# A change to a kernel

A Trainium2 kernel in raw Bass. Each change is traced through the code before it is run; then its result is given, and at the end why.

## The inputs

The reference program's inputs, by name, type and shape:

~~~text
L0_attn_x: float32 [4, 512, 256]
L0_attn_Wx: float32 [512, 256]
L0_attn_Wz: float32 [512, 256]
L0_attn_WB: float32 [8192, 256]
L0_attn_WC: float32 [8192, 256]
L0_attn_Wdt: float32 [64, 256]
L0_attn_Wlam: float32 [64, 256]
L0_attn_Wth: float32 [4096, 256]
L0_attn_A_log: float32 [64]
L0_attn_Bn_w: float32 [128]
L0_attn_Cn_w: float32 [128]
L0_attn_B_bias: float32 [64, 128]
L0_attn_C_bias: float32 [64, 128]
L0_attn_Wout: float32 [256, 512]
L0_ffn_Wr: float32 [64, 256]
L0_ffn_Wg: float32 [64, 256, 96]
L0_ffn_Wu: float32 [64, 256, 96]
L0_ffn_Wd: float32 [64, 96, 256]
~~~

## The kernel

This version passes the check below. Parts that the changes do not touch are left out, as marked.

~~~python
from contextlib import ExitStack
import numpy as np
import concourse.bass as bass
from concourse import mybir
F32 = mybir.dt.float32
F32R = mybir.dt.float32r
ALU = mybir.AluOpType
ACT = mybir.ActivationFunctionType
AX_X = mybir.AxisListType.X
P = 128
BATCH, SEQ, D = 4, 512, 256
SG = 2
KD = D // P
NE, NI, TOPK = 64, 96, 8
GE = 4
GT = GE * NI // P
NG = NE // GE
GW = 3 * GT * D
PIECE = GW // GT
NT = NG * GT
TT = SEQ // P
RT = SG * TT
NU = NT * SG
LAG = SG
NH, HP, NS = 64, 8, 128
NP = NH // 2
CL = 64
NC = SEQ // CL
DIN = NH * HP
KI = DIN // P
UN = 4
PW = 2 * HP
ROWW = 2 * SEQ + NC
BCW, THW = 4 * KD * P, KD * P
EPS_LN, EPS_NORM = 1e-5, 1e-6
MAGIC = 12582912.0
TWO_PI = 6.283185
class Signal:
    def __init__(self, every, ctx, nc, name, ahead=0, unit=1):
        self.sem, self.first, self.unit = ctx.enter_context(nc.semaphore(name)), 1 + ahead, unit
        every.append(self)
    def at(self, n):
        return n * self.unit + self.first
def split_matmul(e, dst, pairs, start, stop):
    n, c, ins = len(pairs) * 3, 0, None
    for (ah, al), (mh, ml) in pairs:
        for a, m in ((ah, mh), (al, mh), (ah, ml)):
            ins = e.matmul(dst, a, m, start=start and c == 0, stop=stop and c == n - 1,
                           skip_group_check=not (start and stop))
            c += 1
    return ins
def build(nc, x_in, w_ffn, w_router, w_bc, w_th, w_x, w_z, w_dtl, w_dth, a_log, w_out, bias_in, norm_w_in,
          sel_ffn_in, ident_in, cst_in, out):
    with ExitStack() as ctx:
        signals = []
        def ev(name, ahead=0):
            return Signal(signals, ctx, nc, name, ahead)
        def arr(name):
            return Signal(signals, ctx, nc, name, unit=16)
        def sb_in(c):
            return lambda name, shape, dt=F32: c.enter_context(nc.sbuf_tensor(name, shape, dt))
        bank = [ctx.enter_context(nc.psum_tensor(f"bank{i}", [P, SEQ], F32)) for i in range(8)]
# ... lines 63 to 73 left out
        CST = {}
# ... lines 75 to 102 left out
        comb_dram = nc.dram_tensor("comb_dram", [NE, 2, SG, SEQ], F32R, kind="Internal").ap().bitcast(F32)
# ... lines 104 to 106 left out
        rot = [sb(f"rot{i}", [P, 4, SEQ]) for i in range(2)]
# ... lines 108 to 118 left out
        st = sb("st", [P, 32 * NC])
        ysb = sb("ysb", [P, TT, DIN])
        decay_t = sb("decay_t", [P, NC, NP, 2])
        rows = sb("rows", [P, ROWW], F32R)
        rrow = sb("rrow", [P, 4, SEQ], F32R)
# ... lines 124 to 136 left out
        one, cum = sb("one", [P, 1]), sb("cum", [P, SEQ])
        ones = one[:, :].to_broadcast([P, SEQ])
        ytmp = cum[0:CL, :]
        afr, rnd = ths, turns
        dth = rot[0][0:NH, 0, :]
        alpha = rot[0][0:NH, 1, :]
        alpha0 = rot[0][0:NH, 2, :]
        dect = rot[0][0:NH, 3, :]
        hrow = rot[1][0:NH, 0:3, :].rearrange("p a b -> p (a b)")[:, 0:ROWW]
        dtk = tmp[:, 0, :].rearrange("p (s t n) -> p s t n", s=2, t=TT)
        lamk = tmp[:, 1, :].rearrange("p (s t n) -> p s t n", s=2, t=TT)
# ... lines 148 to 153 left out
        silu_z = [sqt[:, 0, :], sqt[:, 1, :], sqs[:, 0, :], sqs[:, 1, :]]
        gated = rot[1]
        row_dram = nc.dram_tensor("row_dram", [NP, 4, ROWW], F32R, kind="Internal").ap().bitcast(F32)
        rr_dram = [nc.dram_tensor(f"rr_dram{i}", [2, 8, SEQ], F32R, kind="Internal").ap().bitcast(F32) for i in range(2)]
# ... lines 158 to 170 left out
        PHASES = 2 + SG
        e_xo = ev("e_xo")
        def end_phase(e, n):
            e.drain().then_inc(e_phase.sem, 1)
            e.wait_ge(e_phase.sem, e_phase.at(5 * (n + 1)))
            e.nop(nofuse=True)
        def stream(s):
            if isinstance(s, int):
                return lambda k: xs[:, s, k, :]
            return lambda k: xs[:, bass.ds(s, 1), k, :].rearrange("p a t -> p (a t)")
        e_rb = ev("e_rb")
        LN_TILES = [(xc, sq, xn, xh, xl, std, rstd, bank[2], bank[3]),
# ... lines 183 to 221 left out
        def layernorm_act(e, r, streams, between, split=False):
# ... lines 223 to 229 left out
            between()
            if not split:
                return
            for r, x, xc, sq, xn, h, l, std, rstd, mb, vb in runs:
# ... lines 234 to 237 left out
        def router_pe(e, s, r):
            e.wait_ge(e_xn.sem, e_xn.at(KD * (r + 1)))
            x = (xn, xn1)[s]
            for t in range(TT):
                for k in range(KD):
                    ins = e.matmul(lgb[:, (s * TT + t) * NE:(s * TT + t + 1) * NE], x[:, k, t * P:(t + 1) * P], wr_sb[:, k, :],
                                   start=k == 0, stop=k == KD - 1)
            ins.then_inc(e_lg.sem, 1)
        def comb_pe(e, f):
            e.wait_ge(e_comb.sem, e_comb.at(f + 1))
            e.nop(nofuse=True)
            for s in range(SG):
                for t in range(TT):
                    ins = e.transpose(ctb[s][0:NE, t * P:(t + 1) * P], comb[:, s * TT + t, :], ident[:, :])
            ins.then_inc(e_ct.sem, 1)
        CHAIN = 6
        def router_dve(e, f):
            n = [0]
            def step(ins):
                ins.then_inc(e_chain.sem, 1)
                n[0] += 1
                e.wait_ge(e_chain.sem, e_chain.at(f * CHAIN + n[0]))
                e.nop(nofuse=True)
# ... lines 261 to 278 left out
        def comb_dve(e, f):
            e.wait_ge(e_ch.sem, e_ch.at(f + 1))
            for s in range(SG):
                ins = e.tensor_tensor(comb_l[:, s, :], ctb[s][0:NE, :], comb_h[:, s, :].bitcast(F32), ALU.subtract)
            ins.then_inc(e_cl.sem, 1)
        def router_act(e, f):
            e.wait_ge(e_sub.sem, e_sub.at(f + 1))
            e.activation(ex[:, :, :], lg[:, :, :], ACT.Exp).then_inc(e_ex.sem, 1)
        def comb_act(e, f):
            e.wait_ge(e_ct.sem, e_ct.at(f + 1))
            for s in range(SG):
                ins = e.activation(comb_h[:, s, :], ctb[s][0:NE, :], ACT.Copy)
            ins.then_inc(e_ch.sem, 1)
        def router_sp(e, f):
            e.wait_ge(e_ch.sem, e_ch.at(f + 1))
            e.nop(nofuse=True)
            e.dma_start(comb_dram[:, 0], comb_h[:, :, :].bitcast(F32)).then_inc(a_combw.sem, 16)
            e.wait_ge(e_cl.sem, e_cl.at(f + 1))
            e.nop(nofuse=True)
            e.dma_start(comb_dram[:, 1], comb_l[:, :, :].bitcast(F32)).then_inc(a_combw.sem, 16)
            e.wait_ge(a_combw.sem, a_combw.at(2 * (f + 1)))
            e.nop(nofuse=True)
        DOWNS = NU + LAG
        SPLITS = NG * GT
# ... lines 303 to 306 left out
        def each_group(e, f, body):
            for g in range(2):
                body(g, f * NG + g, 0, True, False)
            with e.Fori(1, NG // 2 - 1) as it:
                for g in range(2):
                    body(g, f * NG + it * 2 + g, it, False, False)
            for g in range(2):
                body(g, f * NG + NG - 2 + g, NG // 2 - 1, False, True)
# ... lines 315 to 317 left out
        def ffn_pe(e, f):
            def down(i, s):
                for m in range(KD):
                    ins = split_matmul(e, acc(s, m)[:, :],
                                       [((wd(w_hi[i // GT], i % GT, m), wd(w_lo[i // GT], i % GT, m)),
                                         (h_hi[hslot(i, s)][:, :], h_lo[hslot(i, s)][:, :]))], False, False)
                ins.then_inc(e_down.sem, 1)
            def group(g, G, it, first, last):
                def gate_up(i, s):
                    u = (G * GT + i) * SG + s
                    x = [(xhs[s][:, k, :], xls[s][:, k, :]) for k in range(KD)]
                    e.wait_ge(e_h.sem, e_h.at(u + 1 - 2))
                    split_matmul(e, gate_bank[s][:, :],
                                          [((wg(w_hi[g], k, i), wg(w_lo[g], k, i)), x[k]) for k in range(KD)], True, True).then_inc(e_g.sem, 1)
                    e.wait_ge(e_h1.sem, e_h1.at(u + 1 - 2))
                    split_matmul(e, up_bank[s][:, :],
                                          [((wu(w_hi[g], k, i), wu(w_lo[g], k, i)), x[k]) for k in range(KD)], True, True).then_inc(e_u.sem, 1)
                for i in range(GT):
                    if i == 0:
                        e.wait_ge(e_wP.sem, e_wP.at(GT * G + 2))
                    if i == 1:
                        e.wait_ge(e_wP.sem, e_wP.at(GT * G + 3))
                    start = first and g == 0 and i == 0
                    if start:
                        for s in range(SG):
# ... lines 343 to 350 left out
                    for s in range(SG):
                        u = (G * GT + i) * SG + s
                        if not start:
                            gate_up(i, s)
                        if i == 0 and s == 0:
                            e.wait_ge(a_comb[g].sem, a_comb[g].at(f * (NG // 2) + it + 1))
                        e.wait_ge(e_silu.sem, e_silu.at(u + 1))
                        e.matmul(gate_bank[s][:, :], sel[:, i, :], comb_rows[g][:, s, :], start=True, stop=True).then_inc(e_cb.sem, 1)
                        if not start:
                            e.wait_ge(e_hl.sem, e_hl.at(u + 1 - LAG))
                            down((g * GT + i - 1) % (2 * GT), s)
# ... lines 362 to 365 left out
        def ffn_start_act(e, f):
            e.wait_ge(a_wraw[0].sem, a_wraw[0].at(f * (NG // 2) + 1))
            for i in range(GT):
                e.activation(piece(w_hi[0], i), piece(w_raw[0], i), ACT.Copy).then_inc(e_wA.sem, 1)
        def ffn_act(e, f):
            def silu(u, s):
                e.wait_ge(e_g.sem, e_g.at(u + 1))
                e.wait_ge(e_h1.sem, e_h1.at(u + 1 - 2))
                e.activation(sg[s][:, :], gate_bank[s][:, :], ACT.Silu).then_inc(e_silu.sem, 1)
            def group(g, G, it, first, last):
                for i in range(GT):
                    for s in range(SG):
                        u = (G * GT + i) * SG + s
                        if first and g == 0 and i == 0:
                            if s == 0:
                                silu(u, 0)
# ... lines 382 to 387 left out
                        e.activation(h_hi[hslot(i, s)][:, :], hf[s][:, :], ACT.Copy).then_inc(e_hh.sem, 1)
                        if s or (last and g):
                            continue
                        nx = 1 - g
# ... lines 392 to 398 left out
        def ffn_pool(e, f):
            def lo(s, i):
                e.tensor_tensor(piece(w_lo[s], i), piece(w_raw[s], i), piece(w_hi[s], i).bitcast(F32), ALU.subtract).then_inc(e_wP.sem, 1)
            for i in range(GT):
                e.wait_ge(e_wA.sem, e_wA.at(f * SPLITS + i + 1))
                lo(0, i)
            def group(g, G, it, first, last):
                if not (last and g):
                    for i in range(GT):
                        e.wait_ge(e_wA.sem, e_wA.at(GT * (G + 1) + i + 1))
                        lo(1 - g, i)
            each_group(e, f, group)
        def ffn_start_dve(e, f):
            for m in range(KD):
                e.memset(wd(w_hi[1], GT - 1, m).bitcast(F32), 0.0)
                e.memset(wd(w_lo[1], GT - 1, m).bitcast(F32), 0.0)
            for sl in range(3 - LAG, 3):
                e.memset(h_hi[sl][:, :].bitcast(F32), 0.0)
                ins = e.memset(h_lo[sl][:, :].bitcast(F32), 0.0)
            ins.then_inc(e_hz.sem, 1)
        def ffn_dve(e, f):
            def group(g, G, it, first, last):
                for i in range(GT):
                    for s in range(SG):
# ... lines 423 to 425 left out
                        e.tensor_tensor(h1[s][:, :], sg[s][:, :], up_bank[s][:, :], ALU.mult).then_inc(e_h1.sem, 1)
                        if first and g == 0 and i == 0 and s == 0:
                            comb_dve(e, f)
                        e.wait_ge(e_cb.sem, e_cb.at(u + 1))
# ... lines 430 to 440 left out
        def ffn_load_sp(e, f):
            for g in range(2):
                e.dma_start(w_raw[g][:, :], w_ffn[g]).then_inc(a_wraw[g].sem, 16)
        def ffn_sp(e, f):
            def group(g, G, it, first, last):
                e.wait_ge(e_cb.sem, e_cb.at(SG * GT * (G - 1)))
                n = it * 2 + g
                src = comb_dram[n * GE:(n + 1) * GE] if isinstance(n, int) else comb_dram[bass.ds(n * GE, GE), :, :, :]
                e.dma_start(comb_rows[g][:, :, :].bitcast(F32), src.rearrange("n h s t -> (n h) s t")).then_inc(a_comb[g].sem, 16)
                if not last:
                    e.wait_ge(e_wP.sem, e_wP.at(GT * (G + 1)))
                    e.dma_start(w_raw[g][:, :], w_ffn[bass.ds(n + 2, 1), :, :].rearrange("a p c -> (a p) c")).then_inc(a_wraw[g].sem, 16)
            each_group(e, f, group)
        ffn_streams = [stream(s) for s in range(SG)]
        def ffn_begin_pe(e, f, r):
            layernorm_pe(e, r, ffn_streams)
            for s in range(SG):
                router_pe(e, s, r + s)
            e.wait_ge(e_xl.sem, e_xl.at(KD * SG * (f + 1)))
        def ffn_begin_act(e, f, r):
            layernorm_act(e, r, ffn_streams, lambda: ffn_start_act(e, f), True)
        def ffn_begin_dve(e, f, r):
            layernorm_dve(e, r, ffn_streams, lambda: ffn_start_dve(e, f), f)
# ... lines 464 to 467 left out
        e_th, e_dtb, e_ths, e_tu, e_cum = ev("e_th", 1), ev("e_dtb"), ev("e_ths"), ev("e_tu"), ev("e_cum")
        e_rnd, e_nfr, e_afr, e_cs = ev("e_rnd"), ev("e_nfr"), ev("e_afr"), ev("e_cs")
        e_rB, e_rC, e_aB, e_xb, e_xcc = ev("e_rB"), ev("e_rC", 2), ev("e_aB"), ev("e_xb"), ev("e_xcc")
        e_t, e_R, e_D, e_xw, e_xp = ev("e_t", 6), ev("e_R"), ev("e_D"), ev("e_xw"), ev("e_xp")
# ... lines 472 to 476 left out
        W = [bank[4], bank[5], bank[6], bank[7]]
        XBANK = [bank[0], bank[1]]
        SSB, YB = bank[2], bank[3]
        pair_w = lambda w, i, k: w[:, (i * KD + k) * P:(i * KD + k + 1) * P]
        xn_k = [xn[:, k, 0:SEQ] for k in range(KD)]
        y4 = lambda a: a.rearrange("p (k h d) -> p k h d", k=NC, h=2 * UN)
        xbanks = [bank[3], W[3], W[0], W[1]]
        def prep_pe(e, b, r):
            def inner(t):
                for k in range(KD):
                    ins = e.matmul(xbanks[t][:, :], xn[:, k, t * P:(t + 1) * P], wx_sb[:, k, :], start=k == 0, stop=k == KD - 1)
                ins.then_inc(e_p2.sem, 1)
# ... lines 489 to 507 left out
            e.nop(nofuse=True)
            for k in range(NC):
                ins = e.matmul(W[2][CL:P, k * CL:(k + 1) * CL], dect[:, k * CL:(k + 1) * CL], ident[0:NH, 0:NH],
                               start=True, stop=True)
            ins.then_inc(e_p5.sem, 1)
            A_pe(e, b * NP + 2, 2, b * (NP // 2) + 2)
        def prep_act(e, b):
# ... lines 515 to 541 left out
            e.wait_ge(e_p5.sem, e_p5.at(b + 1))
            src = W[2][CL:P, :].rearrange("p (k a q) -> p k q a", k=NC, a=2)
            e.activation(decay_t[CL:P, :, :, :], src, ACT.Copy).then_inc(e_p3.sem, 1)
        PREP_STEPS = 10
        e_pd, e_pu, e_p6 = ev("e_pd"), ev("e_pu"), ev("e_p6")
        sp_e, sp_u, sp_l = rot[1][:, 0:2, :], rot[1][:, 2:4, :], btr
        hm, tm = (lambda a: a[0:NH, 0, :]), (lambda a: a[:, 1, :])
        tok = lambda a, s: a[:, 1, (s - 1) * TT * NH:s * TT * NH].rearrange("p (t n) -> p t n", t=TT)
        steps_of = lambda s: W[1 + s][:, :].rearrange("p (t n) -> p t n", t=TT)[:, :, 0:NH]
        tail_of = lambda s: W[1 + s][:, :].rearrange("p (t n) -> p t n", t=TT)[:, :, NH:]
        def prep_dve(e, b):
            n = [0]
            def step(ins):
                ins.then_inc(e_pd.sem, 1)
                n[0] += 1
                e.wait_ge(e_pd.sem, e_pd.at(b * PREP_STEPS + n[0]))
            starts = lambda a: a.rearrange("p (k c) -> p k c", k=NC)[:, :, 0:1]
            e.memset(st_in[:, :], 0.0)
            e.memset(one[:, :], 1.0)
# ... lines 561 to 583 left out
            e.memset(hrow[:, 2 * SEQ:2 * SEQ + 1], 0.0)
            ends = dect.rearrange("p (k c) -> p k c", k=NC)[:, 0:NC - 1, CL - 1]
            e.tensor_copy(hrow[:, 2 * SEQ + 1:ROWW], ends).then_inc(e_p4.sem, 1)
            e.wait_ge(e_p3.sem, e_p3.at(3 * b + 2))
# ... lines 588 to 602 left out
        def attn_load_sp(e, b):
            for s in range(2):
                e.dma_start(th_raw[s][:, :], w_th[s]).then_inc(a_th[s].sem, 16)
                e.dma_start(wb_raw[s][:, :], w_bc[s]).then_inc(a_wb[s].sem, 16)
            for dst, src in ((wx_sb, w_x), (wdtl_sb, w_dtl), (wdth_sb, w_dth),
                             (bias, bias_in), (norm_w, norm_w_in), (neg_a, a_log)):
                e.dma_start(dst[:], src).then_inc(a_aw.sem, 16)
        def early_sp(e, b):
            for i in range(2):
                e.wait_ge(e_pj.sem, e_pj.at(4 * (b * NP + 1 + i)))
                e.nop(nofuse=True)
                e.dma_start(wb_raw[i][:, :], w_bc[2 + i]).then_inc(a_wb[i].sem, 16)
        def prep_sp(e, b):
            for hl, src, evt in ((0, hrow_hi, (e_p3, 3 * b + 2)), (1, hrow_lo, (e_p4b, b + 1))):
# ... lines 617 to 619 left out
                for a in range(2):
                    r = slice(a * NP, (a + 1) * NP)
                    e.dma_start(row_dram[:, 2 * a + hl, 0:SEQ], src[r, 0:SEQ]).then_inc(a_roww.sem, 16)
                    e.dma_start(row_dram[:, 2 * a + hl, 2 * SEQ:ROWW], src[r, 2 * SEQ:ROWW]).then_inc(a_roww.sem, 16)
# ... lines 624 to 631 left out
        def T_pe(e, m, j, cnt):
            e.wait_ge(a_th[j % 2].sem, a_th[j % 2].at(cnt))
            e.wait_ge(e_bt.sem, e_bt.at(2 * (m - 2)))
            for k in range(KD):
                ins = e.matmul(W[2][:, :], pair_w(th_raw[j % 2], 0, k), xn_k[k], start=k == 0, stop=k == KD - 1)
            ins.then_inc(e_th.sem, 1)
            e.wait_ge(e_H.sem, e_H.at(m - 2))
            r = slice(32 * (j % 4), 32 * (j % 4) + 4)
            e.matmul(W[3][:, :], row_sel[r, :], rows[r, 0:SEQ], start=True, stop=True).then_inc(e_dtb.sem, 1)
        def T_dve1(e, m, j):
            e.wait_ge(e_ths.sem, e_ths.at(m + 1))
            e.wait_ge(e_dtb.sem, e_dtb.at(m + 1))
            e.wait_ge(e_nfr.sem, e_nfr.at(m))
            e.tensor_tensor(turns[:, :], ths[:, :], W[3][:, :], ALU.mult).then_inc(e_tu.sem, 1)
            e.wait_ge(e_tu.sem, e_tu.at(m + 1))
            e.tensor_tensor_scan(cum[:, :], ones, turns[:, :], 0.0, ALU.mult, ALU.add).then_inc(e_cum.sem, 1)
        def T_dve2(e, m, j):
            e.wait_ge(e_rnd.sem, e_rnd.at(m + 1))
            e.wait_ge(e_cs.sem, e_cs.at(m))
            e.wait_ge(e_cum.sem, e_cum.at(m + 1))
            e.scalar_tensor_tensor(nfr[:, :], rnd[:, :], MAGIC, cum[:, :], ALU.subtract, ALU.subtract).then_inc(e_nfr.sem, 1)
        def T_act1(e, m, j):
            e.wait_ge(e_th.sem, e_th.at(m + 1))
            e.wait_ge(e_tu.sem, e_tu.at(m))
            e.wait_ge(e_cs.sem, e_cs.at(m))
            e.activation(ths[:, :], W[2][:, :], ACT.Copy, scale=float(1 / (2 * np.pi))).then_inc(e_ths.sem, 1)
        def T_act2(e, m, j):
            e.wait_ge(e_cum.sem, e_cum.at(m + 1))
            e.wait_ge(e_nfr.sem, e_nfr.at(m))
            e.activation(rnd[:, :], cum[:, :], ACT.Identity, bias=magic[:, 0:1]).then_inc(e_rnd.sem, 1)
        def T_act3(e, m, j):
            e.wait_ge(e_nfr.sem, e_nfr.at(m + 1))
            e.wait_ge(e_t.sem, e_t.at(2 * (m - 1)))
            e.activation(afr[:, :], nfr[:, :], ACT.Abs).then_inc(e_afr.sem, 1)
            e.activation(sn[j % 2][:, :], nfr[:, :], ACT.Sin, scale=-TWO_PI)
            e.wait_ge(e_afr.sem, e_afr.at(m + 1))
            e.activation(cs[j % 2][:, :], afr[:, :], ACT.Sin, scale=-TWO_PI, bias=half_pi[:, 0:1]).then_inc(e_cs.sem, 1)
        def A_pe(e, m, j, cnt, parts=range(4)):
            if parts[0] == 0:
                e.wait_ge(a_wb[j % 2].sem, a_wb[j % 2].at(cnt))
            for i in parts:
                e.wait_ge(e_X.sem, e_X.at(4 * m + i - 1))
                for k in range(KD):
                    ins = e.matmul(XBANK[i % 2][:, :], pair_w(wb_raw[j % 2], i, k), xn_k[k], start=k == 0, stop=k == KD - 1)
                ins.then_inc(e_pj.sem, 1)
        def ss_pe(e, m, j):
            if j % 2 == 0:
                e.wait_ge(e_sr.sem, e_sr.at(m // 2 if isinstance(m, int) else m >> 1))
            for ty in range(2):
                e.wait_ge(e_sqs.sem, e_sqs.at(2 * m + ty + 1))
                c = (j % 2) * 2 + ty
                e.matmul(SSB[:, :], one_hot[:, 6 - 2 * c:6 - 2 * c + P], sqs[:, ty, :],
                         start=c == 0, stop=c == 3, skip_group_check=True).then_inc(e_ssm.sem, 1)
        def A_act(e, m, j, parts=range(4)):
            if parts[0] == 0:
                e.wait_ge(e_t.sem, e_t.at(2 * (m - 3)))
            for i in parts:
                e.wait_ge(e_pj.sem, e_pj.at(4 * m + i + 1))
                e.activation(xbc[j % 4][:, i, :], XBANK[i % 2][:, :], ACT.Copy)
                if i % 2 == 0:
                    e.wait_ge(e_sqs.sem, e_sqs.at(2 * m + i // 2))
                e.activation(sqt[:, i % 2, :], XBANK[i % 2][:, :], ACT.Square).then_inc(e_X.sem, 1)
        def A_pool(e, m, types=range(2)):
            for ty in types:
                e.wait_ge(e_X.sem, e_X.at(4 * m + 2 * ty + 2))
                e.wait_ge(e_ssm.sem, e_ssm.at(2 * (m - 1) + ty + 1))
                e.tensor_tensor(sqs[:, ty, :], sqt[:, 0, :], sqt[:, 1, :], ALU.add).then_inc(e_sqs.sem, 1)
        def R_act(e, gm):
            e.wait_ge(e_ssm.sem, e_ssm.at(4 * (gm + 1)))
            e.wait_ge(a_r1.sem, a_r1.at(gm))
            e.activation(stdr, SSB[0:8, :], ACT.Sqrt, scale=1.0 / NS, bias=eps_nm[0:8, 0:1]).then_inc(e_sr.sem, 1)
        def R_dve(e, gm):
            e.wait_ge(a_r1.sem, a_r1.at(gm + 1))
            e.wait_ge(a_r2.sem, a_r2.at(2 * gm))
            e.reciprocal(rc[:, :], rc_in[:, :]).then_inc(e_rc.sem, 1)
            e.wait_ge(e_rc.sem, e_rc.at(2 * gm + 1))
            e.tensor_copy(rc_hi[:, :], rc[:, :]).then_inc(e_rc.sem, 1)
            e.wait_ge(e_rc.sem, e_rc.at(2 * gm + 2))
            e.tensor_tensor(rc_lo[:, :], rc[:, :], rc_hi[:, :].bitcast(F32), ALU.subtract).then_inc(e_rl.sem, 1)
        e_rc = ev("e_rc")
        def R_sp(e, gm, par, cnt):
            e.wait_ge(e_sr.sem, e_sr.at(gm + 1))
            e.nop(nofuse=True)
            e.wait_ge(e_rl.sem, e_rl.at(gm))
            e.nop(nofuse=True)
            e.dma_start(rc_in[:, :], stdr.rearrange("r (c w) -> r c w", w=32)).then_inc(a_r1.sem, 16)
            e.wait_ge(e_rl.sem, e_rl.at(gm + 1))
            e.nop(nofuse=True)
            for hl, src in ((0, rc_hi), (1, rc_lo)):
                dst = rr_dram[par][hl].rearrange("r (c w) -> (r c) w", w=32)
                e.dma_start(dst, src[:, :].bitcast(F32)).then_inc(a_r2.sem, 16)
            e.wait_ge(a_r2.sem, a_r2.at(2 * (gm + 1)))
            e.nop(nofuse=True)
            e.wait_ge(e_rC.sem, e_rC.at(2 * (gm - 1)))
            e.nop(nofuse=True)
            for a in range(2):
                src = rr_dram[par].rearrange("h (g a) t -> a h g t", a=2)[a]
                e.dma_start(rrow[32 * par + 2 * a:32 * par + 2 * a + 2, :, :].bitcast(F32), src).then_inc(a_rr[par].sem, 16)
        def F_pe(e, n, j, cnt):
            par = (j // 2) % 2
            if j % 2 == 0:
                e.wait_ge(a_rr[par].sem, a_rr[par].at(2 * cnt))
            e.wait_ge(e_M.sem, e_M.at(n - 1))
            r = slice(32 * par, 32 * par + 4)
            for ty, evt in ((0, e_rB), (1, e_rC)):
                e.matmul(W[ty][:, :], row_sel[r, :], rrow[r, (j % 2) * 2 + ty, :], start=True, stop=True).then_inc(evt.sem, 1)
        def F_pe2(e, n, j, with_T):
            e.wait_ge(e_ths.sem, e_ths.at(n + 2 if with_T else n + 1))
            r = slice(32 * j, 32 * j + 4)
            e.matmul(W[2][:, :], row_sel[r, :], rows[r, SEQ:2 * SEQ], start=True, stop=True).then_inc(e_aB.sem, 1)
        def F_dve1(e, n, j):
            e.wait_ge(e_X.sem, e_X.at(4 * (n + 1)))
            for ty, src, dst in ((0, e_rB, e_xb), (1, e_rC, e_xcc)):
                e.wait_ge(src.sem, src.at(n + 1))
                for i in (2 * ty, 2 * ty + 1):
                    ins = e.scalar_tensor_tensor(xbc[j][:, i, :], xbc[j][:, i, :], norm_w[:, i:i + 1], W[ty][:, :], ALU.mult, ALU.mult)
                ins.then_inc(dst.sem, 1)
        def F_dve2(e, n, j):
            p2, dk = j % 2, dks[j % 2]
            e.wait_ge(e_aB.sem, e_aB.at(n + 1))
            e.wait_ge(e_M.sem, e_M.at(n - 1))
            e.tensor_tensor_scan(dk, constant("shift_mask"), W[2][:, :], 0.0, ALU.add, ALU.mult).then_inc(e_D.sem, 1)
            e.wait_ge(e_D.sem, e_D.at(n + 1))
            e.wait_ge(e_xp.sem, e_xp.at(n + 1))
            e.wait_ge(e_S.sem, e_S.at(n - 1))
            dend = dk.rearrange("p (c w) -> p c w", w=CL)[:, :, CL - 1:CL].to_broadcast([P, 2 * TT, PW])
            e.scalar_tensor_tensor(xwp[p2][:, :].rearrange("p (c w) -> p c w", w=PW), dend, constant("last_row"),
                                             x1p[j][:, :].rearrange("p (c w) -> p c w", w=PW), ALU.add, ALU.mult).then_inc(e_xw.sem, 1)
        def F_dve3(e, n, j, q, types):
            if types[0] == 0:
                e.wait_ge(e_xcc.sem, e_xcc.at(n + 1))
                e.wait_ge(e_cs.sem, e_cs.at(n + 1))
                e.wait_ge(e_Y.sem, e_Y.at(n - 1))
                e.wait_ge(e_R.sem, e_R.at(n))
            X, R, c, s = xbc[j], rot[j % 2], cs[j % 2], sn[j % 2]
            for ty in types:
                bias_of = lambda i: bias[:, bass.ds(q, 1) if not isinstance(q, int) else slice(q, q + 1), i:i + 1].rearrange("p a c -> p (a c)")
                for o, i, f in ((R[:, 2 * ty, :], 2 * ty, c), (tmp[:, 2 * ty, :], 2 * ty + 1, s),
                                (R[:, 2 * ty + 1, :], 2 * ty, s), (tmp[:, 2 * ty + 1, :], 2 * ty + 1, c)):
                    ins = e.scalar_tensor_tensor(o, X[:, i, :], bias_of(i), f[:, :], ALU.add, ALU.mult)
                ins.then_inc(e_t.sem, 1)
        def F_pool(e, n, j, types):
            R = rot[j % 2]
            for ty in types:
                e.wait_ge(e_t.sem, e_t.at(2 * n + ty + 1))
                e.tensor_tensor(R[:, 2 * ty, :], R[:, 2 * ty, :], tmp[:, 2 * ty, :], ALU.subtract)
                ins = e.tensor_tensor(R[:, 2 * ty + 1, :], R[:, 2 * ty + 1, :], tmp[:, 2 * ty + 1, :], ALU.add)
            if ty == 1:
                ins.then_inc(e_R.sem, 1)
        def XP_pool(e, n, j, q):
            e.wait_ge(e_Y.sem, e_Y.at(n - 3))
            mask = constant("chunk_mask").rearrange("p (c k d) -> p c k d", c=2 * TT, k=2)
            for dst, src in ((x1p, x1), (x2p, x2)):
                v = src[:, bass.ds(2 * q, 2) if not isinstance(q, int) else slice(2 * q, 2 * q + 2), :, :]
                v = v.rearrange("p a t d -> p (a t) d").unsqueeze(2).to_broadcast([P, 2 * TT, 2, HP])
                ins = e.tensor_tensor(dst[j % 4][:, :].rearrange("p (c k d) -> p c k d", c=2 * TT, k=2), v, mask, ALU.mult)
            ins.then_inc(e_xp.sem, 1)
        def K1_pe(e, p, j, with_F, with_T):
            R = rot[j % 2]
            e.wait_ge(e_R.sem, e_R.at(p + 1))
            e.wait_ge(e_tu.sem, e_tu.at(p + 1 + with_F + with_T))
            e.nop(nofuse=True)
            for a in range(2):
                if a and with_F:
                    e.wait_ge(e_xb.sem, e_xb.at(p + 2))
                    e.nop(nofuse=True)
                dst, h = W[3 if a == 0 else 0], slice(CL * a, CL * a + CL)
                for k in range(NC):
                    o = dst[CL * (k % 2):CL * (k % 2) + CL, CL * (k // 2):CL * (k // 2) + CL]
                    for eo in range(2):
                        ins = e.matmul(o, R[h, eo, CL * k:CL * k + CL], R[h, 2 + eo, CL * k:CL * k + CL],
                                       start=eo == 0, stop=eo == 1)
            ins.then_inc(e_G.sem, 1)
            for eo in range(2):
                if with_F:
                    e.wait_ge((e_xcc, e_D)[eo].sem, (e_xcc, e_D)[eo].at(p + 2))
                for t in range(TT):
                    ins = e.transpose(W[1 + eo][:, t * P:(t + 1) * P], R[:, eo, t * P:(t + 1) * P], ident[:, :])
                ins.then_inc(e_bte.sem, 1)
        def K_act(e, p, j):
            for eo in range(2):
                e.wait_ge(e_bte.sem, e_bte.at(2 * p + eo + 1))
                e.wait_ge(e_S.sem, e_S.at(p))
                e.activation(btr[:, eo, :], W[1 + eo][:, :], ACT.Copy).then_inc(e_bt.sem, 1)
        def K_dve1(e, p, j):
            e.wait_ge(e_G.sem, e_G.at(p + 1))
            e.wait_ge(e_D.sem, e_D.at(p + 1))
            e.wait_ge(e_Y.sem, e_Y.at(p))
            half, dk = slice(0, SEQ // 2), dks[j % 2]
            for a in range(2):
                g, c = W[3 if a == 0 else 0][:, half], slice(a * SEQ // 2, (a + 1) * SEQ // 2)
                e.tensor_tensor(m1[:, c], g, dk[:, c], ALU.mult)
                ins = e.tensor_tensor(m2[:, c], g, constant("diag_mask")[:, c], ALU.mult)
            ins.then_inc(e_M.sem, 1)
        def K2_pe(e, p, j):
            e.wait_ge(e_bt.sem, e_bt.at(2 * (p + 1)))
            e.wait_ge(e_xw.sem, e_xw.at(p + 1))
            e.wait_ge(e_M.sem, e_M.at(p + 1))
            xw = xwp[j % 2][:, :].rearrange("p (a t w) -> p a t w", a=2, t=TT)
            S = W[3]
            for eo in range(2):
                for t in range(TT):
                    nk = 2 if t < TT - 1 else 1
                    o = S[:, eo * 128:(eo + 1) * 128].rearrange("p (a d k) -> p a k d", a=2, d=HP)[:, :, 2 * t + 1:2 * t + 1 + nk, :]
                    i = xw[:, :, t, :].rearrange("p a (k d) -> p a k d", k=2)[:, :, 0:nk, :]
                    e.matmul(o, btr[:, eo, t * P:(t + 1) * P], i, start=True, stop=True)
            r = slice(32 * j, 32 * j + 4)
            ends = rows[r, 2 * SEQ:ROWW].unsqueeze(1).to_broadcast([4, 32, NC])
            e.matmul(S[:, 256:512].rearrange("p (c k) -> p c k", k=NC), row_sel[r, :], ends, start=True, stop=True).then_inc(e_S.sem, 1)
        def K_dve2(e, p, j):
            e.wait_ge(e_S.sem, e_S.at(p + 1))
            e.wait_ge(e_Y.sem, e_Y.at(p))
            v = lambda a: a.rearrange("p (c k) -> p c k", k=NC)[:, :, 1:NC]
            e.tensor_tensor(v(st_in[:, :]), v(W[3][:, 0:256]),
                                      constant("head_mask").rearrange("p (c k) -> p c k", k=NC - 1), ALU.mult).then_inc(e_sm.sem, 1)
            e.wait_ge(e_sm.sem, e_sm.at(p + 1))
            e.tensor_tensor_scan(st[:, :], W[3][:, 256:512], st_in[:, :], 0.0, ALU.mult, ALU.add).then_inc(e_H.sem, 1)
        def Y_pe(e, p, j, yev):
            if j == 0:
                e.wait_ge(e_yev.sem, e_yev.at(yev))
            R, y, hist = rot[j % 2], YB[:, :].rearrange("p (k w) -> p k w", k=NC), st[:, :].rearrange("p (o w k) -> p o w k", o=2, k=NC)
            c16 = slice(PW * j, PW * j + PW)
            c4 = lambda a: a.rearrange("p (c k d) -> p c k d", k=2, d=HP)
            for a in range(2):
                for t in range(TT):
                    o = y[0:CL, 2 * t:2 * t + 2, PW * j + HP * a:PW * j + HP * a + HP]
                    for n, (m, x) in enumerate(((m1, x1p), (m2, x2p))):
                        e.matmul(o, m[:, (a * TT + t) * CL:(a * TT + t + 1) * CL], c4(x[j][:, :])[:, a * TT + t],
                                 start=n == 0, stop=n == 1)
            e.wait_ge(e_H.sem, e_H.at(p + 1))
            for k in range(NC):
                for eo in range(2):
                    ins = e.matmul(y[CL:P, k, c16], R[:, 2 + eo, CL * k:CL * k + CL], hist[:, eo, :, k], start=eo == 0, stop=eo == 1)
            ins.then_inc(e_Y.sem, 1)
        def Y_dve(e, p, q4, n):
            e.wait_ge(e_Y.sem, e_Y.at(p + 1))
            if isinstance(q4, int):
                dec, cols = decay_t[CL:P, :, q4:q4 + UN, :], slice(q4 * PW, (q4 + UN) * PW)
            else:
                dec, cols = decay_t[CL:P, :, bass.ds(q4, UN), :], bass.ds(q4 * PW, UN * PW)
            dec = dec.rearrange("p k q a -> p k (q a)").unsqueeze(3).to_broadcast([CL, NC, 2 * UN, HP])
            e.tensor_tensor(y4(ytmp), y4(YB[CL:P, :]), dec, ALU.mult).then_inc(e_ym.sem, 1)
            e.wait_ge(e_ym.sem, e_ym.at(n + 1))
            for h in range(2):
                of = lambda a: a.rearrange("p (t h w) -> p t h w", t=TT, h=2)[:, :, h, :]
                ins = e.tensor_tensor(ysb[h * CL:(h + 1) * CL, :, cols], of(ytmp), of(YB[0:CL, :]), ALU.add)
            ins.then_inc(e_yev.sem, 1)
        e_ym = ev("e_ym")
        def in_turn(j, first, last):
            T = not (last and j == UN - 1)
            A = not last or j == 0
            SS = not last or j <= 1
            RG = j % 2 == 1 and not (last and j == 3)
            K = not (first and j == 0)
            return T, A, SS, RG, K
        def turn_pe(e, b, it, first, last):
            N, Q, NB = b * NP + it * UN, it * UN, NP // UN
            for j in range(UN):
                n, q, p, jp = N + j, Q + j, N + j - 1, (j - 1) % UN
                T, A, SS, RG, K = in_turn(j, first, last)
                ac = b * (NP // 2) + it * 2 + (j + 3) // 2 + 1
                if first and j == 1:
                    e.wait_ge(e_D.sem, e_D.at(n))
                if T:
                    e.wait_ge(a_rows[(j + 1) % 4].sem, a_rows[(j + 1) % 4].at(b * NB + it + 1 + (j == 3)))
                    T_pe(e, n + 1, j + 1, b * (NP // 2) + it * 2 + (j + 1) // 2 + 1)
                if A:
                    A_pe(e, n + 3, j + 3, ac, [0])
                F_pe(e, n, j, b * NB + it + 1)
                F_pe2(e, n, j, T)
                if A:
                    A_pe(e, n + 3, j + 3, ac, [1])
                if SS:
                    ss_pe(e, n + 2, j)
                if last and j >= 2:
                    z_pe(e, b, j - 2)
                if K:
                    K1_pe(e, p, jp, True, T)
                if A:
                    A_pe(e, n + 3, j + 3, ac, [2])
                if K:
                    K2_pe(e, p, jp)
                if A:
                    A_pe(e, n + 3, j + 3, ac, [3])
                if K:
                    Y_pe(e, p, jp, b * NB + it)
        def turn_act(e, b, it, first, last):
            N, Q, NB = b * NP + it * UN, it * UN, NP // UN
            for j in range(UN):
                n, q, p, jp = N + j, Q + j, N + j - 1, (j - 1) % UN
                T, A, SS, RG, K = in_turn(j, first, last)
                gm = b * (NP // 2) + it * 2 + j // 2
                if T:
                    T_act1(e, n + 1, j + 1)
                if A:
                    A_act(e, n + 3, j + 3, [0])
                if T:
                    T_act2(e, n + 1, j + 1)
                if RG:
                    R_act(e, gm + 1)
                if A:
                    A_act(e, n + 3, j + 3, [1])
                if K:
                    K_act(e, p, jp)
                if T:
                    T_act3(e, n + 1, j + 1)
                if last and j >= 2:
                    z_act(e, b, j - 2)
                if A:
                    A_act(e, n + 3, j + 3, [2, 3])
        def turn_pool(e, b, it, first, last):
            N, Q, NB = b * NP + it * UN, it * UN, NP // UN
            for j in range(UN):
                n, q, p, jp = N + j, Q + j, N + j - 1, (j - 1) % UN
                T, A, SS, RG, K = in_turn(j, first, last)
                gm = b * (NP // 2) + it * 2 + j // 2
                if A:
                    A_pool(e, n + 3, [0])
                if T:
                    XP_pool(e, n + 1, j + 1, q + 1)
                F_pool(e, n, j, [0])
                if A:
                    A_pool(e, n + 3, [1])
                F_pool(e, n, j, [1])
        def turn_dve(e, b, it, first, last):
            N, Q, NB = b * NP + it * UN, it * UN, NP // UN
            for j in range(UN):
                n, q, p, jp = N + j, Q + j, N + j - 1, (j - 1) % UN
                T, A, SS, RG, K = in_turn(j, first, last)
                gm = b * (NP // 2) + it * 2 + j // 2
                if j == 1 and not first:
                    Y_dve(e, n - 2, q - 1 - UN, b * NB + it - 1)
                if T:
                    T_dve1(e, n + 1, j + 1)
                F_dve1(e, n, j)
                F_dve2(e, n, j)
                if T:
                    T_dve2(e, n + 1, j + 1)
                early = last and j >= 1
                if early:
                    F_dve3(e, n, j, q, [0])
                if K:
                    K_dve1(e, p, jp)
                if not early:
                    F_dve3(e, n, j, q, [0])
                if RG:
                    R_dve(e, gm + 1)
                if K:
                    if last and j >= 2:
                        F_dve3(e, n, j, q, [1])
                    K_dve2(e, p, jp)
                if not (last and j >= 2):
                    F_dve3(e, n, j, q, [1])
        def turn_sp(e, b, it, first, last):
            N, Q, NB = b * NP + it * UN, it * UN, NP // UN
            for j in range(UN):
                n, q, p, jp = N + j, Q + j, N + j - 1, (j - 1) % UN
                T, A, SS, RG, K = in_turn(j, first, last)
                gm = b * (NP // 2) + it * 2 + j // 2
                if not (last and j >= 2):
                    e.wait_ge(e_S.sem, e_S.at(n - 1))
                    e.nop(nofuse=True)
                    s = (j + 2) % 4
                    src = row_dram[q + 2] if isinstance(q, int) else row_dram[bass.ds(q + 2, 1)].rearrange("a r w -> (a r) w")
                    e.dma_start(rows[32 * s:32 * s + 4, :].bitcast(F32), src).then_inc(a_rows[s].sem, 16)
                if not (last and j >= 1):
                    e.wait_ge(e_th.sem, e_th.at(n + 2))
                    e.nop(nofuse=True)
                    src = w_th[q + 3] if isinstance(q, int) else w_th[bass.ds(q + 3, 1)].rearrange("a p w -> (a p) w")
                    e.dma_start(th_raw[(j + 1) % 2][:, :], src).then_inc(a_th[(j + 1) % 2].sem, 16)
                if not last:
                    e.wait_ge(e_pj.sem, e_pj.at(4 * (n + 3)))
                    e.nop(nofuse=True)
                    src = w_bc[q + 4] if isinstance(q, int) else w_bc[bass.ds(q + 4, 1)].rearrange("a p w -> (a p) w")
                    e.dma_start(wb_raw[j % 2][:, :], src).then_inc(a_wb[j % 2].sem, 16)
                if RG:
                    R_sp(e, gm + 1, (j // 2 + 1) % 2, b * NB + it + 1)
        def pairs_pe(e, b):
            N, NB, G = b * NP, NP // UN, b * (NP // 2)
            e.wait_ge(e_p3.sem, e_p3.at(3 * b + 3))
            e.wait_ge(e_x12.sem, e_x12.at(b + 1))
            e.wait_ge(a_rows[0].sem, a_rows[0].at(b * NB + 1))
            T_pe(e, N, 0, G + 1)
            e.wait_ge(e_tu.sem, e_tu.at(N + 1))
            turn_pe(e, b, 0, True, False)
            with e.Fori(1, NB - 1) as it:
                turn_pe(e, b, it, False, False)
            turn_pe(e, b, NB - 1, False, True)
            p, j = N + NP - 1, UN - 1
            z_pe(e, b, 2)
            K1_pe(e, p, j, False, False)
            K2_pe(e, p, j)
            z_pe(e, b, 3)
            Y_pe(e, p, j, 0)
        def pairs_act(e, b):
            N, NB, G = b * NP, NP // UN, b * (NP // 2)
            R_act(e, G)
            A_act(e, N + 2, 2)
            T_act1(e, N, 0)
            T_act2(e, N, 0)
            T_act3(e, N, 0)
            turn_act(e, b, 0, True, False)
            with e.Fori(1, NB - 1) as it:
                turn_act(e, b, it, False, False)
            turn_act(e, b, NB - 1, False, True)
            p, j = N + NP - 1, UN - 1
            K_act(e, p, j)
            z_act(e, b, 2)
            z_act(e, b, 3)
        def pairs_pool(e, b):
            N, NB, G = b * NP, NP // UN, b * (NP // 2)
            A_pool(e, N)
            A_pool(e, N + 1)
            e.wait_ge(e_x12.sem, e_x12.at(b + 1))
            XP_pool(e, N, 0, 0)
            A_pool(e, N + 2)
            turn_pool(e, b, 0, True, False)
            with e.Fori(1, NB - 1) as it:
                turn_pool(e, b, it, False, False)
            turn_pool(e, b, NB - 1, False, True)
        def pairs_dve(e, b):
            N, NB, G = b * NP, NP // UN, b * (NP // 2)
            R_dve(e, G)
            T_dve1(e, N, 0)
            T_dve2(e, N, 0)
            turn_dve(e, b, 0, True, False)
            with e.Fori(1, NB - 1) as it:
                turn_dve(e, b, it, False, False)
            turn_dve(e, b, NB - 1, False, True)
            p, j = N + NP - 1, UN - 1
            K_dve1(e, p, j)
            K_dve2(e, p, j)
            Y_dve(e, p, NP - UN, b * NB + NB - 1)
        def pairs_sp(e, b):
            N, NB, G = b * NP, NP // UN, b * (NP // 2)
            R_sp(e, G, 0, b * NB + 1)
            e.wait_ge(e_th.sem, e_th.at(N + 1))
            e.nop(nofuse=True)
            e.dma_start(th_raw[0][:, :], w_th[2]).then_inc(a_th[0].sem, 16)
            turn_sp(e, b, 0, True, False)
            with e.Fori(1, NB - 1) as it:
                turn_sp(e, b, it, False, False)
            turn_sp(e, b, NB - 1, False, True)
            e.wait_ge(e_t.sem, e_t.at(2 * (N + NP - 3)))
            e.nop(nofuse=True)
            e.dma_start(wz_sb, w_z).then_inc(a_tw.sem, 16)
            e.dma_start(wo_sb, w_out).then_inc(a_tw.sem, 16)
        def z_pe(e, b, f):
            e.wait_ge(a_tw.sem, a_tw.at(2 * (b + 1)))
            if f >= 2:
                e.wait_ge(e_sz.sem, e_sz.at(KI * b + f - 1))
            for k in range(KD):
                ins = e.matmul(XBANK[f % 2][:, :], wz_sb[:, k, f * P:(f + 1) * P], xn[:, k, 0:SEQ], start=k == 0, stop=k == KD - 1)
            ins.then_inc(e_z.sem, 1)
        def z_act(e, b, f):
            e.wait_ge(e_ssm.sem, e_ssm.at(2 * (b + 1) * NP))
            e.wait_ge(e_z.sem, e_z.at(KI * b + f + 1))
            e.activation(silu_z[f], XBANK[f % 2][:, :], ACT.Silu).then_inc(e_sz.sem, 1)
        def tail_pe(e, b):
            e.wait_ge(e_sz.sem, e_sz.at(KI * (b + 1)))
            e.wait_ge(e_yev.sem, e_yev.at((b + 1) * (NP // UN)))
            for f in range(KI):
                for t in range(TT):
                    ins = e.transpose(bank[f][:, t * P:(t + 1) * P], ysb[:, t, f * P:(f + 1) * P], ident[:, :])
                ins.then_inc(e_yT.sem, 1)
            e.wait_ge(e_gt.sem, e_gt.at(KI * (b + 1)))
            for m in range(KD):
                for f in range(KI):
                    ins = e.matmul(bank[4 + m][:, :], wo_sb[:, f, m * P:(m + 1) * P], gated[:, f, :], start=f == 0, stop=f == KI - 1)
                ins.then_inc(e_o.sem, 1)
        def tail_dve(e, b, s):
            e.wait_ge(e_Y.sem, e_Y.at((b + 1) * NP))
            for f in range(KI):
                e.wait_ge(e_sz.sem, e_sz.at(KI * b + f + 1))
                e.wait_ge(e_yT.sem, e_yT.at(KI * b + f + 1))
                e.tensor_tensor(gated[:, f, :], silu_z[f], bank[f][:, :], ALU.mult).then_inc(e_gt.sem, 1)
            for m in range(KD):
                e.wait_ge(e_o.sem, e_o.at(KD * b + m + 1))
                e.tensor_tensor(stream(s)(m), stream(s)(m), bank[4 + m][:, :], ALU.add)
        NCONST = 4
        LNS = 3 * SG
        seq_of = lambda a, n: a[bass.ds(n, 1), :, :, :].rearrange("a p k t -> (a p) k t")
        block = ctx.enter_context(nc.Block())
        def start_signals(e, n):
            for v in signals[n::5]:
                e.sem_inc(v.sem, v.first)
        @block.tensor
        def _(e):
# ... lines 1120 to 1231 left out
def feature_major(w):
    return np.ascontiguousarray(w.reshape(-1, P, w.shape[1]).transpose(1, 0, 2))
def arrays_of(a):
    x = a["L0_attn_x"].transpose(0, 2, 1).reshape(BATCH, KD, P, SEQ).transpose(0, 2, 1, 3)
    groups = []
    for n in range(NG):
        s = slice(n * GE, (n + 1) * GE)
        g, u = (a[w][s].transpose(1, 0, 2).reshape(KD, P, GT * P).transpose(1, 0, 2).reshape(P, -1)
                for w in ("L0_ffn_Wg", "L0_ffn_Wu"))
        d = a["L0_ffn_Wd"][s].reshape(GT, P, D).transpose(1, 0, 2).reshape(P, -1)
        groups.append(np.concatenate([g, u, d], axis=1))
    def tiles(w, eo):
        w = w.reshape(NP, 2, -1, eo, D).transpose(0, 3, 4, 1, 2).reshape(NP, eo, KD, P, P)
        return w.transpose(0, 3, 1, 2, 4)
# ... lines 1246 to 1249 left out
    nw = np.concatenate([np.tile(a[w].reshape(NS // 2, 2), (2, 1)) for w in ("L0_attn_Bn_w", "L0_attn_Cn_w")], axis=1)
# ... lines 1251 to 1260 left out
    last = (p % CL == CL - 1).astype(np.float32)[:, None]
    head = (p[:, None, None, None, None] // CL == np.arange(2)[None, None, :, None, None]) * np.ones((P, 2, 2, HP, NC - 1))
    chunk = (p[:, None, None, None] // CL == np.arange(2)[None, None, :, None]) * np.ones((P, 2 * TT, 2, HP))
    row_sel = ((p[:, None] % 32) // 2 == p[None] // CL) * np.ones((P, P))
# ... lines 1265 to 1286 left out
def kernel(**inputs):
    import concourse.bacc as bacc
    from concourse.bass_utils import run_bass_kernel_spmd
    arrays = arrays_of({k: np.asarray(v) for k, v in inputs.items()})
    nc = bacc.Bacc("TRN2", target_bir_lowering=False, num_devices=1)
    args = [nc.dram_tensor(n, v.shape, mybir.dt.from_np(v.dtype), kind="ExternalInput").ap() for n, v in arrays.items()]
    out = nc.dram_tensor("out_x", (BATCH, P, KD, SEQ), F32, kind="ExternalOutput").ap()
    build(nc, *args, out)
    r = run_bass_kernel_spmd(nc, [arrays], core_ids=[0])
    got = r.results[0]["out_x"]
    return np.ascontiguousarray(got.transpose(0, 3, 2, 1).reshape(BATCH, SEQ, D))
~~~

## The check

Each version is built for the chip and then run in the instruction-level simulator with its race detector on. The run must end, and the outputs must be finite and agree with the reference within bounds. A version can fail by a data race, a semaphore race, a deadlock, NaN or inf, wrong values, a read of memory that it has not written, or a refusal by the build. The simulator fills memory that was never written with NaN and refuses most reads of bytes that still belong to an earlier tile. The race detector takes semaphore waits and drains, with what follows from them, as order. Queue order serves between TensorE's matmuls and transposes, except in the row-tile case below; on another engine it does not order a compute instruction's write after an earlier compute instruction's read, whatever the distance. It also counts as data races, when nothing orders them, two engines on one PSUM bank and 32-partition quadrant, reads included; two matmuls from different row tiles of one tiling mode into one bank and quadrant; and two Pool instructions in which different Q7 cores both read or both write the same 16 partitions, the cores being counted from each operand's start partition. A wait on an engine's compute instruction covers its earlier compute instructions. Most reads of SBUF or PSUM bytes last written under another tensor's name are refused, padding included.

## Change 1, to the kernel above

~~~diff
--- before.py
+++ after.py
@@ -846,11 +846,10 @@
                                       constant("head_mask").rearrange("p (c k) -> p c k", k=NC - 1), ALU.mult).then_inc(e_sm.sem, 1)
             e.wait_ge(e_sm.sem, e_sm.at(p + 1))
             e.tensor_tensor_scan(st[:, :], W[3][:, 256:512], st_in[:, :], 0.0, ALU.mult, ALU.add).then_inc(e_H.sem, 1)
-        def Y_pe(e, p, j, yev):
+        def Y1_pe(e, p, j, yev):
             if j == 0:
                 e.wait_ge(e_yev.sem, e_yev.at(yev))
-            R, y, hist = rot[j % 2], YB[:, :].rearrange("p (k w) -> p k w", k=NC), st[:, :].rearrange("p (o w k) -> p o w k", o=2, k=NC)
-            c16 = slice(PW * j, PW * j + PW)
+            y = YB[:, :].rearrange("p (k w) -> p k w", k=NC)
             c4 = lambda a: a.rearrange("p (c k d) -> p c k d", k=2, d=HP)
             for a in range(2):
                 for t in range(TT):
@@ -858,18 +857,22 @@
                     for n, (m, x) in enumerate(((m1, x1p), (m2, x2p))):
                         e.matmul(o, m[:, (a * TT + t) * CL:(a * TT + t + 1) * CL], c4(x[j][:, :])[:, a * TT + t],
                                  start=n == 0, stop=n == 1)
+        def Y2_pe(e, p, j):
+            R, y, hist = rot[j % 2], YB[:, :].rearrange("p (k w) -> p k w", k=NC), st[:, :].rearrange("p (o w k) -> p o w k", o=2, k=NC)
+            c16 = slice(PW * j, PW * j + PW)
             e.wait_ge(e_H.sem, e_H.at(p + 1))
             for k in range(NC):
                 for eo in range(2):
                     ins = e.matmul(y[CL:P, k, c16], R[:, 2 + eo, CL * k:CL * k + CL], hist[:, eo, :, k], start=eo == 0, stop=eo == 1)
             ins.then_inc(e_Y.sem, 1)
-        def Y_dve(e, p, q4, n):
+        def Y_dve(e, p, q4, n, nfr_done):
             e.wait_ge(e_Y.sem, e_Y.at(p + 1))
             if isinstance(q4, int):
                 dec, cols = decay_t[CL:P, :, q4:q4 + UN, :], slice(q4 * PW, (q4 + UN) * PW)
             else:
                 dec, cols = decay_t[CL:P, :, bass.ds(q4, UN), :], bass.ds(q4 * PW, UN * PW)
             dec = dec.rearrange("p k q a -> p k (q a)").unsqueeze(3).to_broadcast([CL, NC, 2 * UN, HP])
+            e.wait_ge(e_nfr.sem, e_nfr.at(nfr_done))
             e.tensor_tensor(y4(ytmp), y4(YB[CL:P, :]), dec, ALU.mult).then_inc(e_ym.sem, 1)
             e.wait_ge(e_ym.sem, e_ym.at(n + 1))
             for h in range(2):
@@ -890,13 +893,18 @@
                 n, q, p, jp = N + j, Q + j, N + j - 1, (j - 1) % UN
                 T, A, SS, RG, K = in_turn(j, first, last)
                 ac = b * (NP // 2) + it * 2 + (j + 3) // 2 + 1
+                Y = not (first and j < 2)
                 if first and j == 1:
                     e.wait_ge(e_D.sem, e_D.at(n))
                 if T:
                     e.wait_ge(a_rows[(j + 1) % 4].sem, a_rows[(j + 1) % 4].at(b * NB + it + 1 + (j == 3)))
                     T_pe(e, n + 1, j + 1, b * (NP // 2) + it * 2 + (j + 1) // 2 + 1)
+                if Y:
+                    Y1_pe(e, n - 2, (j - 2) % UN, b * NB + it)
                 if A:
                     A_pe(e, n + 3, j + 3, ac, [0])
+                if Y:
+                    Y2_pe(e, n - 2, (j - 2) % UN)
                 F_pe(e, n, j, b * NB + it + 1)
                 F_pe2(e, n, j, T)
                 if A:
@@ -913,8 +921,6 @@
                     K2_pe(e, p, jp)
                 if A:
                     A_pe(e, n + 3, j + 3, ac, [3])
-                if K:
-                    Y_pe(e, p, jp, b * NB + it)
         def turn_act(e, b, it, first, last):
             N, Q, NB = b * NP + it * UN, it * UN, NP // UN
             for j in range(UN):
@@ -959,14 +965,14 @@
                 n, q, p, jp = N + j, Q + j, N + j - 1, (j - 1) % UN
                 T, A, SS, RG, K = in_turn(j, first, last)
                 gm = b * (NP // 2) + it * 2 + j // 2
-                if j == 1 and not first:
-                    Y_dve(e, n - 2, q - 1 - UN, b * NB + it - 1)
                 if T:
                     T_dve1(e, n + 1, j + 1)
                 F_dve1(e, n, j)
                 F_dve2(e, n, j)
                 if T:
                     T_dve2(e, n + 1, j + 1)
+                if j == 1 and not first:
+                    Y_dve(e, n - 2, q - 1 - UN, b * NB + it - 1, n + 1 + T)
                 early = last and j >= 1
                 if early:
                     F_dve3(e, n, j, q, [0])
@@ -1019,10 +1025,13 @@
             turn_pe(e, b, NB - 1, False, True)
             p, j = N + NP - 1, UN - 1
             z_pe(e, b, 2)
+            Y1_pe(e, p - 1, j - 1, 0)
+            Y2_pe(e, p - 1, j - 1)
             K1_pe(e, p, j, False, False)
             K2_pe(e, p, j)
             z_pe(e, b, 3)
-            Y_pe(e, p, j, 0)
+            Y1_pe(e, p, j, 0)
+            Y2_pe(e, p, j)
         def pairs_act(e, b):
             N, NB, G = b * NP, NP // UN, b * (NP // 2)
             R_act(e, G)
@@ -1061,7 +1070,7 @@
             p, j = N + NP - 1, UN - 1
             K_dve1(e, p, j)
             K_dve2(e, p, j)
-            Y_dve(e, p, NP - UN, b * NB + NB - 1)
+            Y_dve(e, p, NP - UN, b * NB + NB - 1, N + NP)
         def pairs_sp(e, b):
             N, NB, G = b * NP, NP // UN, b * (NP // 2)
             R_sp(e, G, 0, b * NB + 1)
~~~

### Trace

1. The diff, hunk by hunk.
   - `Y_pe` becomes `Y1_pe` (m1/m2 × x1p/x2p into `YB` = bank[3] partitions 0-63, with the `e_yev` wait) and `Y2_pe` (rot and st into bank[3] partitions 64-127, with the `e_H` wait and the `e_Y` increment).
   - `Y_dve` gains `nfr_done` and a wait on `e_nfr` before it writes `ytmp` (`cum[0:CL]`).
   - `turn_pe`: Y for pair n-1 at the end of turn n is removed. Y for pair n-2 now comes after `T_pe`, with `A_pe` part 0 between its halves, under `Y = not (first and j < 2)`.
   - `turn_dve`: `Y_dve` at j == 1 moves from before `T_dve1` to after `T_dve2`.
   - `pairs_pe` and `pairs_dve`: the epilogues get Y(p-1) and Y(p), and `nfr_done = N + NP`.

2. Coverage, with N = 0 and NP = 32. The first block (it=0) runs Y at j=2 and j=3, for pairs 0 and 1. At it=1, j=0..3 gives pairs 2, 3, 4, 5. The last block (n=28..31) gives pairs 26..29. The epilogue has p=31, j=3, so `Y1_pe(e, p - 1, j - 1, 0)` is pair 30 in slot 2, then comes pair 31 in slot 3. All 32 are issued once and in order. Slot `(j - 2) % UN` equals pair % 4, and `rot[j % 2]` has the pair's parity. `e_Y` still counts 32 per sequence.

3. Does Y1 read m1, m2, x1p and x2p before they are ready? Y1(n-2) has no data wait of its own. In turn n-1, `K2_pe(n-2)` waited `e_xw.at(n-1)` and `e_M.at(n-1)`. `e_M` is incremented on the last m2 write of `K_dve1(n-2)`, covering its earlier instructions. `F_dve2(n-2)` waits `e_xp.at(n-1)` before it increments `e_xw`, and `XP_pool` increments on its last product, x2p. Both waits stand earlier on the TensorE stream, so the data is ordered.

4. Does a later writer hit these operands, now that Y runs a turn later?
   - m1/m2: `K_dve1(n-1)` waits `e_Y.at(n-1)`, meaning pairs 0..n-2 are done. Covered.
   - st and st_in: `K_dve2(n-1)` waits the same value.
   - rot: `F_dve3(n)` waits `e_Y.at(n-1)` before it writes `rot[n % 2]`, the buffer of pair n-2. Pool then follows `e_t`.
   - x1p/x2p: `XP_pool(n+1)` waits `e_Y.at(n-2)`, so pair n-3, the last user of slot (n+1)%4, is done.
   These waits already allowed a lag of two, so each is exact now.

5. Are there banks whose protection was the old end-of-turn `e_H` wait? The old Y(n-2) held TensorE at the end of turn n-1 until `K_dve2(n-2)` had read W[3]. Next in turn n, `T_pe(n+1)` writes W[2] after `e_bt.at(2(n-1))`, meaning both `K_act(n-2)` reads are over. It writes W[3] after its own `e_H.at(n-1)`. Where T is false (last, j=3), `Y2_pe` waits `e_H.at(n-1)` before K1 writes W[3]. In the epilogue Y2(p-1) waits `e_H.at(p)` before `K1_pe(p)`. `F_pe` writes W[0] and W[1] under `e_M.at(n-1)` and the `e_bt` wait of the earlier K2. Nothing was left uncovered.

6. Bank 3 between TensorE and VectorE. At it=1, j=1, Y2 issues pair 3, the last of group 0; `Y_dve(e, n - 2, ...)` has p=3 and waits `e_Y.at(4)`. The next write to bank 3 is Y1 for pair 4 at j=2, slot 0, which waits `e_yev.at(b*NB + 1)`: group 0's `Y_dve` done. At it=0, j=2 it waits `b*NB`, all of the previous sequence. In the last block (it=7), j=2 waits `b*NB+7`, given by `Y_dve` at j=1. Group 7 finishes with pair 31 in the epilogue, and the final `Y_dve` waits `e_Y.at(N+32)`. `A_pe` part 0 between the halves writes XBANK, bank 0 or 1. `xbanks[0]` is bank[3] too, but only in prep; `pairs_pe` waits `e_x12` first, whose increment lies in left-out lines, and that wait is untouched.

7. Row tiles and accumulation. Y1 and Y2 contract 128 partitions. The neighbours, `T_pe`'s four-row matmul into W[3], `F_pe`'s into W[0]/W[1] and K1's 64-row halves, go to other banks. Inside bank 3 each start/stop pair is adjacent, so a later start's clearing of written bits meets no open group; the skill's PSUM page says bits, not data, are cleared.

8. `ytmp` shares `cum`. At j=1, T is true even in the last block, so `nfr_done` is n+2. `T_dve2(n+1)` increments `e_nfr` to exactly that count, having read `cum`. It first waited `e_rnd.at(n+2)`, so ScalarE's `T_act2(n+1)` read is over as well. Afterwards the scan of `T_dve1(n+2)` rewrites `cum`: it waits `e_tu.at(n+3)`, an increment on a VectorE instruction issued after the adds of `Y_dve`, and a wait on it covers those reads. The product to add order keeps `e_ym`. For the final call N+32 equals the last `T_dve2` (m = N+31). The register-plus-bool sum `n + 1 + T` has the form already built in `p + 1 + with_F + with_T`.

9. Can the new order deadlock? Take it=1, j=1, n=5. VectorE at `Y_dve` needs Y2(3), before which TensorE needs `T_pe(6)` (`e_H.at(4)`, `e_bt.at(8)`, both from turn 4) and `A_pe` part 0 (`e_X.at(31)`, from ScalarE's turn 4). None needs VectorE past `Y_dve`. At j=2, TensorE's `e_yev` wait needs that `Y_dve`, which precedes `K_dve1(4)`; K1(4) is issued in turn 5 without it. `F_dve3(5)` needs `e_Y.at(4)`, issued early in turn 5. In the epilogue `K_dve1(31)` needs `e_Y.at(31)`, and Y(30) is issued ahead of K1(31). `z_pe(b, 2)` before it needs `e_sz` from `z_act(b, 0)` in turn 30. No cycle appears.

10. Sequence end. `gated` (rot[1]) is written after `tail_dve` waits `e_Y.at((b+1)*NP)`, which covers the late Y(30). The SP load of `wz_sb`/`wo_sb` waits on `e_t` only; the aliases of those names are left out, so an overlap with a Y operand cannot be tested. `turn_sp` gates rows by `e_S`, and Y reads no rows.

11. Weighing. No fault was found. The riskiest access is the moved `ytmp` write onto `cum`, closed by `e.wait_ge(e_nfr.sem, e_nfr.at(nfr_done))` before it and the `e_tu` wait ahead of the next scan. Next is Y2's delayed read of `rot[j % 2]`, closed by `e_Y.at(n - 1)` in `F_dve3`. The expected result is a pass; the residual risk lies in left-out aliases.

Verdict before the run: it passes the check (chance of passing: 90 in 100).

### Result

The version passed the check. It also gave the right result on a Trainium2 chip.

## Why change 1 passed

A near version failed with a data race:

~~~text
RaceCondition: Single-core race (core 0)
WRITE(cum) without proper synchronization with prior op READ(cum) which is DVE instruction #506, but this WRITE is only synchronized with DVE instructions through #504.
Prior Instruction I-9192 : DVE TensorScalarPtr wait:S[e_cum]>=R[DVE_tmp_9099] out=[dt.float32@nfr_set:[[512, 128], [1, 512]]] in=[dt.float32@turns_set:[[512, 128], [1, 512]], 12582912, dt.float32@cum_set:[[512, 128], [1, 512]]] op0=AluOpType.subtract reverse0=False op1=AluOpType.subtract reverse1=False apply_transpose=False is_tensor_scalar_addr=False is_scalar_tensor_tensor=True is_tensor_tensor_scan=False negate_second_output=False  update:S[e_nfr]++1
[cut]
~~~

From that version to this one:

~~~diff
--- before.py
+++ after.py
@@ -866,5 +866,5 @@
                     ins = e.matmul(y[CL:P, k, c16], R[:, 2 + eo, CL * k:CL * k + CL], hist[:, eo, :, k], start=eo == 0, stop=eo == 1)
             ins.then_inc(e_Y.sem, 1)
-        def Y_dve(e, p, q4, n):
+        def Y_dve(e, p, q4, n, nfr_done):
             e.wait_ge(e_Y.sem, e_Y.at(p + 1))
             if isinstance(q4, int):
@@ -873,4 +873,5 @@
                 dec, cols = decay_t[CL:P, :, bass.ds(q4, UN), :], bass.ds(q4 * PW, UN * PW)
             dec = dec.rearrange("p k q a -> p k (q a)").unsqueeze(3).to_broadcast([CL, NC, 2 * UN, HP])
+            e.wait_ge(e_nfr.sem, e_nfr.at(nfr_done))
             e.tensor_tensor(y4(ytmp), y4(YB[CL:P, :]), dec, ALU.mult).then_inc(e_ym.sem, 1)
             e.wait_ge(e_ym.sem, e_ym.at(n + 1))
@@ -972,5 +973,5 @@
                     T_dve2(e, n + 1, j + 1)
                 if j == 1 and not first:
-                    Y_dve(e, n - 2, q - 1 - UN, b * NB + it - 1)
+                    Y_dve(e, n - 2, q - 1 - UN, b * NB + it - 1, n + 1 + T)
                 early = last and j >= 1
                 if early:
@@ -1070,5 +1071,5 @@
             K_dve1(e, p, j)
             K_dve2(e, p, j)
-            Y_dve(e, p, NP - UN, b * NB + NB - 1)
+            Y_dve(e, p, NP - UN, b * NB + NB - 1, N + NP)
         def pairs_sp(e, b):
             N, NB, G = b * NP, NP // UN, b * (NP // 2)
~~~

The easiest place to break was `Y_dve`'s move to after `T_dve2` in `turn_dve`. Its product writes `ytmp`, which is `cum[0:CL, :]`, and `T_dve2`, directly before it on the same engine, reads `cum` in its `scalar_tensor_tensor`. The check's rule is that VectorE queue order does not order a write after an earlier read, so a wait or an explicit drain must.

The near version lacked one. Its message names that pair: a WRITE(cum) against the READ(cum) of DVE instruction #506, the subtract that takes `turns_set` and `cum_set` and increments `e_nfr`; the write was synchronized only through #504.

This version adds `e.wait_ge(e_nfr.sem, e_nfr.at(nfr_done))` before the product. At j == 1 the argument `n + 1 + T` is n+2, since T is true there even in the last block; `T_dve2(n+1)` makes the increment that meets it. The final call's `N + NP` is met by `T_dve2` for pair N+31.

In the kernel before the change, `Y_dve` stood ahead of `T_dve1`, after the previous turn's `K_dve2`. That waits on `e_sm` for its own product, a VectorE instruction issued after that turn's `T_dve2`, so the earlier read of `cum` was already ordered.

The later Y is also covered: `F_dve3` waits `e_Y.at(n - 1)` before rewriting `rot[j % 2]`, and `XP_pool` waits `e_Y.at(n - 3)`.

The trace in hindsight. The forecast was right. Step 8 decided it: it tied `ytmp` to `cum`, computed `nfr_done` as n+2 and matched it to `T_dve2(n+1)`, the read named in the near version's message. Steps 3 and 4 closed the delayed operands and step 6 the bank 3 hand-over, with counts that recompute. Two points rested on left-out lines: the increment of `e_x12` in step 6 and the aliases of `wz_sb` and `wo_sb` in step 10. The pass settles both for the simulator's check, and the chip run gave the right result.

To carry over. When a VectorE write to a buffer under a second name is moved behind a VectorE read of it, check for a semaphore wait that covers that read, and count its target at the first, middle and last calls.
